# A change to a kernel

A Trainium2 kernel in Tile for eight cores. Each change is traced through the code before it is run; then its result is given, and at the end why.

## The inputs

From the reference program:

~~~python
kernel_name = 'mk_conv_attn_hybrid_d2_conv_nhwc768_r4_42ea50'
~~~

The reference program's inputs, by name, type and shape, before any split over the cores:

~~~text
x: bfloat16 [8, 16, 16, 192]
L0_conv_n1_w: bfloat16 [192]
L0_conv_n1_b: bfloat16 [192]
L0_conv_qkv_w: bfloat16 [192, 576]
L0_conv_qkv_b: bfloat16 [576]
L0_conv_proj_w: bfloat16 [192, 192]
L0_conv_proj_b: bfloat16 [192]
L0_conv_rel_pos_h: bfloat16 [27, 16]
L0_conv_rel_pos_w: bfloat16 [27, 16]
L0_conv_n2_w: bfloat16 [192]
L0_conv_n2_b: bfloat16 [192]
L0_conv_lin1_w: bfloat16 [192, 768]
L0_conv_lin1_b: bfloat16 [768]
L0_conv_lin2_w: bfloat16 [768, 192]
L0_conv_lin2_b: bfloat16 [192]
L1_attn_W_qkv: bfloat16 [192, 576]
L1_attn_b_qkv: bfloat16 [576]
L1_attn_W_out: bfloat16 [192, 192]
L1_attn_b_out: bfloat16 [192]
L1_ffn_phi: bfloat16 [4, 256, 192]
L1_ffn_w1: bfloat16 [4, 192, 768]
L1_ffn_b1: bfloat16 [4, 768]
L1_ffn_w2: bfloat16 [4, 768, 192]
L1_ffn_b2: bfloat16 [4, 192]
~~~

## The kernel

This version passes the check below.

~~~python
from contextlib import ExitStack
import numpy as np
import ml_dtypes
from concourse import mybir
from concourse.kernels.custom_comms.operand import DstId, remote_transfer
from concourse.libnrt import PhysicalAddress, get_dma_mask_from_physical, logical_to_physical_core_id
BF = mybir.dt.bfloat16
F32 = mybir.dt.float32
AF = mybir.ActivationFunctionType
OP = mybir.AluOpType
AX = mybir.AxisListType
NEG = -1.0e30
def input_shard_spec():
    return {"x": (("core_a", "core_b", "hbm"), None, None, None)}
def _pads():
    head = [(kh, kw) for kh in range(2) for kw in range(2)]
    rest = [(kh, kw) for kh in range(14) for kw in range(14) if not (kh < 2 and kw < 2)]
    return head + rest
def _const_main():
    ident = np.eye(128, dtype=np.float32)
    blkh = np.zeros((128, 128), np.float32)
    blkw = np.zeros((128, 128), np.float32)
    for j in range(4):
        for c in range(16):
            blkh[32 * j + c, 32 * j + c] = 0.25
        for w in range(4):
            blkw[32 * j + 16 + w, 32 * j + 14 + w] = 1.0
    keys = []
    for r in range(14):
        for c in range(14):
            keys.append(("A", r, c))
    for r in range(16):
        for c in (14, 15):
            keys.append(("B" if r < 14 else "D", r % 14, c % 14))
    for r in (14, 15):
        for c in range(14):
            keys.append(("C", r % 14, c))
    for kh, kw in _pads():
        keys.append(("P", kh, kw))
    ow = np.zeros((32, 452), np.float32)
    for i, (w, kh, kw) in enumerate(keys):
        ow[kw, i] = 1.0
        ow[18, i] = 1.0
        valid = {
            "A": w == "A",
            "B": w == "B" or (w == "P" and kw >= 2),
            "C": w == "C" or (w == "P" and kh >= 2),
            "D": w == "D" or (w == "P" and (kh >= 2 or kw >= 2)),
        }
        for wi, wn in enumerate("ABCD"):
            if not valid[wn]:
                ow[14 + wi, i] = NEG
    ow = np.tile(ow, (4, 1))
    cm = np.where(np.arange(128)[None, :] <= np.arange(128)[:, None], 0.0, NEG)
    cmx = np.concatenate([cm, np.zeros((128, 128)), cm, cm.T, np.zeros((128, 128)), cm.T], 1)
    sel = np.zeros((128, 196), np.float32)
    for q in range(14):
        for k in range(14):
            sel[q - k + 13, q * 14 + k] = 1.0
    return np.concatenate([ident, blkh, blkw, sel, ow, cmx], 1).astype(ml_dtypes.bfloat16)
def _const_rows():
    tok = np.zeros((19, 256), np.float32)
    for i in range(256):
        r, c = divmod(i, 16)
        tok[0, i] = 1
        tok[1 + r % 14, i] = 1
        tok[15 + (0 if r < 14 and c < 14 else 1 if r < 14 else 2 if c < 14 else 3), i] = 1
    pad = np.zeros((19, 196), np.float32)
    for i, (kh, kw) in enumerate(_pads()):
        pad[0, i] = 1
        pad[1 + kh, i] = 1
    wq = np.zeros((19, 12, 32), np.float32)
    wk = np.zeros((19, 12, 32), np.float32)
    for w in range(4):
        wq[15 + w, :, 16 + w] = 1
    for kh in range(14):
        wk[1 + kh, :, 16 + kh] = 1
    return np.concatenate([tok, pad, wq.reshape(19, 384), wk.reshape(19, 384)], 1).astype(ml_dtypes.bfloat16)
def kernel(tc, ins, outs):
    nc = tc.nc
    V, S, G, T = nc.vector, nc.scalar, nc.gpsimd, nc.tensor
    out = outs[0]
    cmain = nc.inline_tensor(_const_main(), name="cmain")
    crows = nc.inline_tensor(_const_rows(), name="crows")
    with tc.sbuf_pool(name="sb", bufs=1) as sb:
        x_sb = sb.tile([128, 2, 192], BF, name="x_sb")
        wqkv = sb.tile([115, 2, 576], BF, name="wqkv")
        CW = 128 * 3 + 452 + 768 + 196
        cb = sb.tile([128, CW], BF, name="cb")
        r1 = sb.tile([115, 256 + 196 + 768], BF, name="r1")
        aff = sb.tile([96, 4, 2], BF, name="aff")
        rel_raw = sb.tile([27, 2, 16], BF, name="rel_raw")
        wz = sb.tile([128, 512], BF, name="wz")
        ident = cb[:, 0:128]
        blkh = cb[:, 128:256]
        blkw = cb[:, 256:384]
        selc = cb[0:27, 384:580]
        ow = cb[:, 580:1032]
        cmx = cb[:, 1032:1416]
        cmxT = cb[:, 1416:1800]
        hT1 = r1[:, 0:256]
        cpad = r1[:, 256:452]
        wq1 = r1[:, 452:836]
        wk1 = r1[:, 836:1220]
        def zero(eng, ap):
            eng.memset(ap.bitcast(F32), 0.0)
        nc.sync.dma_start(out=x_sb[:], in_=ins["x"][:, :, :, :].rearrange("b h w d -> (b h w) d").rearrange("(p t) d -> p t d", t=2))
        nc.scalar.dma_start(out=wqkv[0:96, :, :], in_=ins["L0_conv_qkv_w"][:, :].rearrange("(k p) n -> p k n", p=96))
        nc.sync.dma_start(out=cb[:, 0:580], in_=cmain[:, 0:580])
        nc.scalar.dma_start(out=r1[96:115, :], in_=crows[:, :])
        S.preload_act_table_set("natural_log_exp_and_others")
        affn = ("L0_conv_n1_w", "L0_conv_n1_b", "L0_conv_n2_w", "L0_conv_n2_b")
        aff32 = sb.tile([96, 4, 2], F32, name="aff32")
        for i, n in enumerate(affn[0:2]):
            nc.gpsimd.dma_start(out=aff32[:, i, :], in_=ins[n][:].rearrange("(k p) -> p k", p=96), allow_slow_non_contiguous=True)
        wqk0 = sb.tile([96, 2, 12, 32], BF, name="wqk0")
        rel_rep = sb.tile([27, 2, 4, 32], BF, name="rel_rep")
        epsb = sb.tile([128, 2], F32, name="epsb")
        th = sb.tile([128, 14, 128], BF, name="th")
        tw = sb.tile([128, 14, 128], BF, name="tw")
        vs = sb.tile([128, 4, 12, 32], BF, name="vs")
        ngA = sb.tile([98, 3, 2, 4, 32], BF, name="ngA")
        ngB = sb.tile([128, 3, 160], BF, name="ngB")
        qh = sb.tile([128, 3, 260], BF, name="qh")
        rw = sb.tile([128, 3, 260], BF, name="rw")
        ones32 = sb.tile([128, 32], BF, name="ones32")
        onesr = sb.tile([128, 128], BF, name="onesr")
        wqk0f = wqk0[:]
        wsrc = wqkv[:].rearrange("p k (s n c) -> p k s n c", s=3, n=12)
        wq1h = wq1.rearrange("p (n c) -> p n c", n=12)
        wk1h = wk1.rearrange("p (n c) -> p n c", n=12)
        zero(V, wqkv[96:115, 1, :])
        zero(V, wz[:])
        V.memset(epsb[:], 1e-5)
        nc.sync.dma_start(out=wqkv[96:97, 1, :], in_=ins["L0_conv_qkv_b"][:].rearrange("(o n) -> o n", o=1))
        nc.sync.dma_start(out=rel_raw[:, 0, :], in_=ins["L0_conv_rel_pos_h"][:, :])
        nc.sync.dma_start(out=rel_raw[:, 1, :], in_=ins["L0_conv_rel_pos_w"][:, :])
        nc.sync.dma_start(out=cb[:, 580:CW], in_=cmain[:, 580:CW])
        zero(V, wqk0[:].rearrange("p a b c -> p (a b c)"))
        zero(V, r1[0:96, 452:1220])
        with tc.manual_schedule(engines={mybir.EngineType.Pool}):
            G.memset(rel_rep[:], 0.0)
            G.memset(qh[:, :, 256:260], 0.0)
            G.memset(rw[:, :, 256:260], 0.0)
            zero(G, ngA[:].rearrange("p a b c d -> p (a b c d)"))
            zero(G, ngB[:].rearrange("p a b -> p (a b)"))
            G.memset(ones32[:], 1.0)
            G.memset(onesr[:], 1.0)
            G.tensor_copy(out=th[:].rearrange("p a b -> p (a b)").bitcast(F32).rearrange("p (a b) -> p a b", a=14), in_=blkh.bitcast(F32).unsqueeze(1).to_broadcast([128, 14, 64]))
            G.tensor_copy(out=rel_rep[:, :, :, 0:16], in_=rel_raw[:].unsqueeze(2).to_broadcast([27, 2, 4, 16]))
            G.tensor_copy(out=tw[:].rearrange("p a b -> p (a b)").bitcast(F32).rearrange("p (a b) -> p a b", a=14), in_=blkw.bitcast(F32).unsqueeze(1).to_broadcast([128, 14, 64]))
            zero(G, vs[:].rearrange("p a b c -> p (a b c)"))
            G.memset(vs[:, :, :, 16:17], 1.0)
        def ln_stats(src, t, w):
            st, mv, rs = w
            V.bn_stats(out=st[:, t, :], in_=src[:, t, :])
            V.bn_aggr(out=mv[:, t, :], in_=st[:, t, :])
            S.activation(out=rs[:, t:t + 1], in_=mv[:, t, 1:2], func=AF.Ln, bias=epsb[:, 0:1])
            S.activation(out=rs[:, t:t + 1], in_=rs[:, t:t + 1], func=AF.Exp, scale=-0.5)
        def ln_apply(src, dst, t, w):
            st, mv, rs = w
            V.tensor_scalar(out=dst[:, t, :], in0=src[:, t, :], scalar1=mv[:, t, 0:1], scalar2=rs[:, t:t + 1], op0=OP.subtract, op1=OP.mult)
        def ln_tiles(nm):
            return (sb.tile([128, 2, 6], F32, name=f"st_{nm}"), sb.tile([128, 2, 2], F32, name=f"mv_{nm}"), sb.tile([128, 2], F32, name=f"rs_{nm}"))
        ALL = {mybir.EngineType.PE, mybir.EngineType.Pool, mybir.EngineType.Activation, mybir.EngineType.DVE}
        with tc.psum_pool(name="ps1", bufs=1) as ps, tc.manual_schedule(engines=ALL) as _, ExitStack() as later:
            def bank(tag, n, dt=F32, cols=None):
                return ps.tile([128, cols or (512 if dt == F32 else 1024)], dt, name=f"ps_{tag}", tag=tag, bufs=n)
            def pair():
                return ps.tile([128, 2, 512], F32, name="ps_sc", tag="sc", bufs=2)
            p = pair()
            for _ in range(8):
                T.matmul(p[:, 0, 0:512], lhsT=wz[:, 0:128], rhs=wz[:], start=True, stop=True)
            st1_, mv1_, rs1_ = ln_tiles("ln1")
            xc1 = sb.tile([128, 2, 192], BF, name="xc1")
            dl1 = sb.tile([128, 2, 128], BF, name="dl1")
            for t in range(2):
                V.bn_stats(out=st1_[:, t, :], in_=x_sb[:, t, :])
            for t in range(2):
                V.bn_aggr(out=mv1_[:, t, :], in_=st1_[:, t, :])
            S.activation(out=rs1_[:], in_=mv1_[:, :, 1], func=AF.Ln, bias=epsb[:, 0:1])
            S.activation(out=rs1_[:], in_=rs1_[:], func=AF.Exp, scale=-0.5)
            for t in range(2):
                V.tensor_scalar(out=xc1[:, t, :], in0=x_sb[:, t, :], scalar1=mv1_[:, t, 0:1], scalar2=None, op0=OP.subtract)
            V.tensor_copy(out=wqk0f[:, 1, :, 0:16], in_=wsrc[0:96, 0, 1, :, :])
            for t in range(2):
                V.tensor_scalar(out=dl1[:, t, :], in0=ident, scalar1=rs1_[:, t:t + 1], scalar2=None, op0=OP.mult)
            hT0 = sb.tile([96, 256], BF, name="hT0")
            tps = [bank("st", 3), bank("st", 3)]
            for t in range(2):
                for k in range(2):
                    T.matmul(tps[k][0:96, t * 128:(t + 1) * 128], lhsT=xc1[:, t, k * 96:(k + 1) * 96], rhs=dl1[:, t, :], start=True, stop=True)
            S.copy(out=wqk0f[:, 0, :, 0:16], in_=wsrc[0:96, 0, 0, :, :])
            S.copy(out=wq1h[0:97, :, 0:16], in_=wsrc[0:97, 1, 0, :, :])
            V.tensor_copy(out=wk1h[0:97, :, 0:16], in_=wsrc[0:97, 1, 1, :, :])
            S.activation(out=hT0[:].rearrange("c (p t) -> c t p", t=2), in_=tps[0][0:96, 0:256].rearrange("c (t p) -> c t p", t=2), func=AF.Identity, scale=aff32[:, 0, 0:1], bias=aff32[:, 1, 0:1])
            V.tensor_scalar(out=hT1[0:96, :].rearrange("c (p t) -> c t p", t=2), in0=tps[1][0:96, 0:256].rearrange("c (t p) -> c t p", t=2), scalar1=aff32[:, 0, 1:2], scalar2=aff32[:, 1, 1:2], op0=OP.mult, op1=OP.add)
            rps = []
            for i in range(2):
                p = pair()
                T.matmul(p[:, 0, 0:196], lhsT=rel_rep[:, i, :, :].rearrange("p j c -> p (j c)"), rhs=selc, start=True, stop=True)
                rps.append(p)
            def tabs(js, which=(0, 1)):
                for (tab, off), p, cp in [(((th, 16), (tw, 0))[i], rps[i], (S.copy, V.tensor_copy)[i]) for i in which]:
                    for j in js:
                        cp(
                            out=tab[32 * j:32 * j + 16, :, 32 * j + off:32 * j + off + 14],
                            in_=p[32 * j:32 * j + 16, 0, 0:196].rearrange("p (a b) -> p a b", a=14),
                        )
            qs = sb.tile([128, 3, 256], BF, name="qs")
            kS = sb.tile([128, 3, 452], BF, name="kS")
            tabs((0, 1), (0,))
            tabs((0,), (1,))
            for g in range(3):
                p = bank("st", 3)
                T.matmul(p[:, 0:256], lhsT=wqk0f[:, 0, 4 * g:4 * g + 4, :].rearrange("p a b -> p (a b)"), rhs=hT0[:], start=True, stop=False)
                T.matmul(p[:, 0:256], lhsT=wq1[:, g * 128:(g + 1) * 128], rhs=hT1, start=False, stop=True)
                (V.tensor_copy if g == 1 else S.copy)(out=qs[:, g, :], in_=p[:, 0:256])
                if g == 1:
                    tabs((2, 3), (0,))
                    tabs((1, 2, 3), (1,))
            def permute_out(dst, src, eng):
                sv = src.rearrange("p (r c) -> p r c", r=16)
                eng(out=dst[:, 0:196].rearrange("p (r c) -> p r c", r=14), in_=sv[:, 0:14, 0:14])
                eng(out=dst[:, 196:228].rearrange("p (r c) -> p r c", r=16), in_=sv[:, :, 14:16])
                eng(out=dst[:, 228:256].rearrange("p (r c) -> p r c", r=2), in_=sv[:, 14:16, 0:14])
            def kproj(g):
                p = bank("st", 3)
                T.matmul(p[:, 0:256], lhsT=wqk0f[:, 1, 4 * g:4 * g + 4, :].rearrange("p a b -> p (a b)"), rhs=hT0[:], start=True, stop=False)
                T.matmul(p[:, 0:256], lhsT=wk1[:, g * 128:(g + 1) * 128], rhs=hT1, start=False, stop=True)
                permute_out(kS[:, g, 0:256], p[:, 0:256], V.tensor_copy if g == 0 else S.copy)
            qsv = qs[:].rearrange("p g (r c) -> p g r c", r=16)
            kproj(0)
            for hb in range(2):
                pv = pair()[:, 0, 0:384].rearrange("p (r g c) -> p r g c", r=8, g=3)
                for r in range(8):
                    R = hb * 8 + r
                    T.matmul(pv[:, r, :, :], lhsT=th[:, R % 14, :], rhs=qsv[:, :, R, :], start=True, stop=True)
                pg = pv.transpose([0, 2, 1, 3])
                na = 8 if hb == 0 else 6
                cp = S.copy
                cp(out=qh[:, :, hb * 112:hb * 112 + na * 14].rearrange("p g (r c) -> p g r c", c=14), in_=pg[:, :, 0:na, 0:14])
                cp(out=qh[:, :, 196 + hb * 16:196 + hb * 16 + 16].rearrange("p g (r c) -> p g r c", c=2), in_=pg[:, :, :, 14:16])
                if hb == 1:
                    cp(out=qh[:, :, 228:256].rearrange("p g (r c) -> p g r c", c=14), in_=pg[:, :, 6:8, 0:14])
            for hb in range(2):
                pv = bank("st", 3)[:, 0:384].rearrange("p (w g r) -> p w g r", w=8, g=3)
                for w_ in range(8):
                    W = hb * 8 + w_
                    T.matmul(pv[:, w_, :, :], lhsT=tw[:, W % 14, :], rhs=qsv[:, :, :, W], start=True, stop=True)
                pg = pv.transpose([0, 2, 3, 1])
                nw = 8 if hb == 0 else 6
                cp = V.tensor_copy if hb == 0 else S.copy
                cp(out=rw[:, :, 0:196].rearrange("p g (r c) -> p g r c", c=14)[:, :, :, hb * 8:hb * 8 + nw], in_=pg[:, :, 0:14, 0:nw])
                cp(out=rw[:, :, 228:256].rearrange("p g (r c) -> p g r c", c=14)[:, :, :, hb * 8:hb * 8 + nw], in_=pg[:, :, 14:16, 0:nw])
                if hb == 1:
                    cp(out=rw[:, :, 196:228].rearrange("p g (r c) -> p g r c", c=2), in_=pg[:, :, :, 6:8])
            later.enter_context(tc.manual_schedule(engines={mybir.EngineType.PE, mybir.EngineType.Pool}))
            def kpads():
                for gs in ((0, 1), (2,)):
                    p = bank("st", 3)
                    for n_, g in enumerate(gs):
                        T.matmul(p[:, n_ * 196:n_ * 196 + 196], lhsT=wk1[96:115, g * 128:(g + 1) * 128], rhs=cpad[96:115, :], start=True, stop=True)
                    S.copy(out=kS[:, gs[0]:gs[-1] + 1, 256:452], in_=p[:, 0:196 * len(gs)].rearrange("p (g n) -> p g n", n=196))
            hp0 = sb.tile([96, 256], BF, name="hp0")
            hp1 = sb.tile([97, 256], BF, name="hp1")
            permute_out(hp0[:], hT0[:], G.tensor_copy)
            permute_out(hp1[:], hT1[0:97, :], G.tensor_copy)
            wp = sb.tile([128, 3, 192], BF, name="wp")
            zero(G, wp[:].rearrange("p a b -> p (a b)"))
            for j in range(4):
                nc.sync.dma_start(
                    out=wp[32 * j:32 * j + 16, :, :],
                    in_=ins["L0_conv_proj_w"][:, :].rearrange("(g j c) n -> j c g n", j=4, c=16)[j],
                )
            nc.sync.dma_start(out=wp[16:17, 0, :], in_=ins["L0_conv_proj_b"][:].rearrange("(o n) -> o n", o=1))
            for i, n in enumerate(affn[2:4]):
                nc.sync.dma_start(out=aff[:, 2 + i, :], in_=ins[n][:].rearrange("(k p) -> p k", p=96), allow_slow_non_contiguous=True)
            G.tensor_copy(out=aff32[:, 2:4, :], in_=aff[:, 2:4, :])
            hT2 = sb.tile([97, 2, 256], BF, name="hT2")
            G.memset(hT2[96:97, 1, :], 1.0)
            hT3 = sb.tile([97, 2, 256], BF, name="hT3")
            G.memset(hT3[96:97, 1, :], 1.0)
            v1s = sb.tile([128, 2, 3, 128], BF, name="v1s")
            G.memset(v1s[:, :, :, 64:128], 1.0)
            slT = sb.tile([128, 2, 1024], BF, name="slT")
            zero(G, slT[96:128, :, :].rearrange("p a b -> p (a b)"))
            G.memset(slT[96:97, 1, :], 1.0)
            ys = sb.tile([128, 8, 193], BF, name="ys")
            G.memset(ys[:, :, 192:193], 1.0)
            wl1 = sb.tile([97, 2, 768], BF, name="wl1")
            nc.sync.dma_start(out=wl1[0:96, :, :], in_=ins["L0_conv_lin1_w"][:, :].rearrange("(k p) n -> p k n", p=96))
            nc.sync.dma_start(out=wl1[96:97, 1, :], in_=ins["L0_conv_lin1_b"][:].rearrange("(o n) -> o n", o=1))
            wl2 = sb.tile([128, 6, 192], BF, name="wl2")
            nc.sync.dma_start(out=wl2[:], in_=ins["L0_conv_lin2_w"][:, :].rearrange("(k p) n -> p k n", p=128))
            phin = sb.tile([128, 8, 192], BF, name="phin")
            nc.sync.dma_start(out=phin[:], in_=ins["L1_ffn_phi"][:, :, :].rearrange("e s d -> (e s) d").rearrange("(i p) d -> p i d", p=128))
            bb = sb.tile([128, 6, 192], BF, name="bb")
            brow = sb.tile([97, 2, 192], BF, name="brow")
            nc.sync.dma_start(out=brow[96:97, 0, :], in_=ins["L0_conv_lin2_b"][:].rearrange("(o n) -> o n", o=1))
            wa1 = sb.tile([97, 2, 576], BF, name="wa1")
            nc.sync.dma_start(out=wa1[0:96, :, :], in_=ins["L1_attn_W_qkv"][:, :].rearrange("(k p) n -> p k n", p=96))
            nc.sync.dma_start(out=wa1[96:97, 1, :], in_=ins["L1_attn_b_qkv"][:].rearrange("(o n) -> o n", o=1))
            wo1 = sb.tile([96, 2, 192], BF, name="wo1")
            nc.sync.dma_start(out=wo1[:], in_=ins["L1_attn_W_out"][:, :].rearrange("(h p) n -> p h n", p=96))
            nc.sync.dma_start(out=brow[96:97, 1, :], in_=ins["L1_attn_b_out"][:].rearrange("(o n) -> o n", o=1))
            nc.sync.dma_start(out=bb[:, 2:6, :], in_=ins["L1_ffn_b2"][:, :].partition_broadcast(128))
            w1 = sb.tile([128, 4, 2, 768], BF, name="w1")
            zero(G, w1[96:128, :, :, :].rearrange("p a b c -> p (a b c)"))
            for e in range(4):
                nc.sync.dma_start(out=w1[0:96, e, :, :], in_=ins["L1_ffn_w1"][e, :, :].rearrange("(k p) n -> p k n", p=96))
            nc.sync.dma_start(out=w1[96:97, :, 1, :], in_=ins["L1_ffn_b1"][:, :].rearrange("(o e) n -> o e n", o=1))
            w2 = sb.tile([128, 4, 6, 192], BF, name="w2")
            for e in range(4):
                nc.sync.dma_start(out=w2[:, e, :, :], in_=ins["L1_ffn_w2"][e, :, :].rearrange("(m p) n -> p m n", p=128))
            phT = sb.tile([128, 2, 1024], BF, name="phT")
            zero(G, phT[96:128, :, :].rearrange("p a b -> p (a b)"))
            hT4 = sb.tile([128, 2, 256], BF, name="hT4")
            zero(G, hT4[96:128, :, :].rearrange("p a b -> p (a b)"))
            every = sb.tile([128, 7, 384], BF, name="every")
            G.memset(every[:], 0.0)
            wv0 = wqkv[0:96, 0, 384:576]
            wv1 = wqkv[0:97, 1, 384:576]
            def vproj(tls):
                for tl in tls:
                    p = bank("st", 3)
                    nr = 98 if tl == 0 else 128
                    if tl == 1:
                        for u in range(2):
                            T.matmul(p[:, u * 192:(u + 1) * 192], lhsT=r1[96:115, 196 + 128 * u:324 + 128 * u], rhs=wqkv[96:115, 1, 384:576], start=True, stop=True)
                    for u, lo, hi in ((0, 0, 98), (1, 98, 196)) if tl == 0 else ((0, 196, 256),):
                        po = p[0:hi - lo, u * 192:(u + 1) * 192]
                        T.matmul(po, lhsT=hp0[:, lo:hi], rhs=wv0, start=True, stop=False)
                        T.matmul(po, lhsT=hp1[:, lo:hi], rhs=wv1, start=False, stop=True)
                    for u in range(2):
                        S.copy(out=vs[0:nr, 2 * tl + u, :, 0:16], in_=p[0:nr, u * 192:(u + 1) * 192].rearrange("p (n c) -> p n c", n=12))
            def warm(p, n):
                for _ in range(n):
                    T.matmul(p, lhsT=wz[:, 0:128], rhs=wz[:], start=True, stop=True)
            rw2 = sb.tile([128, 3, 256], BF, name="rw2")
            otn = sb.tile([128, 3, 256], BF, name="otn")
            B32 = [slice(32 * j, 32 * j + 32) for j in range(4)]
            def s_a(g, jps):
                pp = {jp: pair() for jp in jps}
                js = [2 * jp + u for jp in jps for u in range(2)]
                for t in range(2):
                    for st_, (lq, rk) in enumerate(((qh, None), (rw, ow))):
                        for j in js:
                            T.matmul(pp[j // 2][0:98, j % 2, t * 196:(t + 1) * 196], lhsT=lq[B32[j], g, t * 98:(t + 1) * 98],
                                     rhs=kS[B32[j], g, 0:196] if rk is None else rk[B32[j], 0:196], start=st_ == 0, stop=st_ == 1)
                for jp in jps:
                    V.tensor_reduce(out=ngA[:, g, :, 2 * jp:2 * jp + 2, 18].rearrange("p t j -> p j t"),
                                    in_=pp[jp][0:98, :, 0:392].rearrange("p j (t n) -> p j t n", t=2), axis=AX.X, op=OP.max, negate=True)
            def s_b(g):
                p = pair()
                for st_, (lq, rk) in enumerate(((qh, None), (rw, ow))):
                    for j in (0, 2, 1, 3):
                        hf = slice(64 * (j % 2), 64 * (j % 2) + 64)
                        T.matmul(p[hf, j // 2, 0:256], lhsT=lq[B32[j], g, 196:260],
                                 rhs=kS[B32[j], g, 196:452] if rk is None else rk[B32[j], 196:452], start=st_ == 0, stop=st_ == 1)
                V.tensor_reduce(out=ngB[:, g, 50:115:64], in_=p[:, :, 0:256], axis=AX.X, op=OP.max, negate=True)
            def maxrow(g):
                p = bank("st", 3)
                T.matmul(p[:, 0:256], lhsT=ident, rhs=rw[:, g, 0:256], start=True, stop=False, skip_group_check=True)
                for t in range(2):
                    T.matmul(p[:, t * 98:(t + 1) * 98], lhsT=ngA[:, g, t, :, :].rearrange("p j c -> p (j c)"), rhs=ident[0:98, 0:98], start=False, stop=False, skip_group_check=True)
                T.matmul(p[:, 196:256], lhsT=ngB[:, g, 32:160], rhs=ident[:, 0:60], start=False, stop=False, skip_group_check=True)
                T.matmul(p[:, 196:256], lhsT=ngB[:, g, 0:128], rhs=ident[:, 64:124], start=False, stop=True, skip_group_check=True)
                (V.tensor_copy if g == 2 else S.copy)(out=rw2[:, g, :], in_=p[:, 0:256])
            pts = {}
            def s_t(g, jps):
                js = [2 * jp + u for jp in jps for u in range(2)]
                if len(js) == 4:
                    pq = [pair(), pair()]
                    pp = {j: pq[j // 2][:, j % 2, :] for j in js}
                else:
                    pp = {j: bank("st", 3)[:] for j in js}
                for lo, k0, q0, nq in ((0, 0, 0, 196), (196, 98, 0, 196), (392, 196, 196, 60), (452, 324, 196, 60)):
                    for st_, (lk, rq) in enumerate(((None, qh), (ow, rw2))):
                        for j in js:
                            T.matmul(pp[j][:, lo:lo + nq], lhsT=kS[B32[j], g, k0:k0 + 128] if lk is None else lk[B32[j], k0:k0 + 128],
                                     rhs=rq[B32[j], g, q0:q0 + nq], start=st_ == 0, stop=st_ == 1)
                for j in js:
                    pt = sb.tile([128, 512], BF, name="pt", tag="pt", bufs=8)
                    S.activation(out=pt[:], in_=pp[j], func=AF.Exp)
                    pts[g, j] = pt
            avp = {}
            def av(g, js=(0, 1, 2, 3)):
                if g not in avp:
                    avp[g] = bank("st", 3) if g == 1 else bank("mo", 1)
                p = avp[g]
                for base in (0, 256):
                    for kc in range(2):
                        for j in js:
                            lt = vs[0:98, kc, 4 * g + j, :] if base == 0 else ones32[0:98, :]
                            T.matmul(p[B32[j], base:base + 196], lhsT=lt, rhs=pts[g, j][0:98, kc * 196:(kc + 1) * 196], start=kc == 0, stop=kc == 1, tile_position=(0, 32 * j))
                    for kc in range(2):
                        for j in js:
                            lt = vs[:, 2 + kc, 4 * g + j, :] if base == 0 else ones32[:, :]
                            T.matmul(p[B32[j], base + 196:base + 256], lhsT=lt, rhs=pts[g, j][:, 392 + kc * 60:392 + (kc + 1) * 60], start=kc == 0, stop=kc == 1, tile_position=(0, 32 * j))
            def norm(g):
                p = avp[g]
                rz = sb.tile([128, 256], F32, name="rz", tag="rz", bufs=2)
                S.activation(out=rz[:], in_=p[:, 256:512], func=AF.Ln)
                S.activation(out=rz[:], in_=rz[:], func=AF.Exp, scale=-1.0)
                ov = otn[:, g, :].rearrange("p (r c) -> p r c", r=16)
                for lo, hi, r0, r1_, c0, c1 in ((0, 196, 0, 14, 0, 14), (196, 228, 0, 16, 14, 16), (228, 256, 14, 16, 0, 14)):
                    V.tensor_tensor(
                        out=ov[:, r0:r1_, c0:c1],
                        in0=p[:, lo:hi].rearrange("p (r c) -> p r c", r=r1_ - r0),
                        in1=rz[:, lo:hi].rearrange("p (r c) -> p r c", r=r1_ - r0),
                        op=OP.mult,
                    )
            pw = bank("mo", 1)[:, 0:512]
            s_a(0, (0, 1))
            kpads()
            kproj(1)
            kproj(2)
            warm(pw, 2)
            s_b(0)
            vproj((0,))
            s_a(1, (0,))
            maxrow(0)
            s_a(1, (1,))
            warm(pw, 1)
            s_t(0, (0,))
            s_b(1)
            s_t(0, (1,))
            s_a(2, (0,))
            maxrow(1)
            s_a(2, (1,))
            vproj((1,))
            s_b(2)
            s_t(1, (0,))
            av(0)
            maxrow(2)
            s_t(1, (1,))
            norm(0)
            s_t(2, (0, 1))
            av(1)
            norm(1)
            av(2)
            norm(2)
        LNEXP = "natural_log_exp_and_others"
        mine = sb.tile([128, 2, 192], BF, name="mine")
        h4 = sb.tile([128, 2, 192], BF, name="h4")
        t3 = sb.tile([128, 2, 192], F32, name="t3")
        with tc.manual_schedule(engines=ALL), tc.psum_pool(name="ps2", bufs=1, reuse_waits="tile") as ps:
            def bk(dt=F32, tag="pb", n=3):
                return ps.tile([128, 512 if dt == F32 else 1024], dt, name=tag, tag=tag, bufs=n)
            def sbk(dt=F32):
                return bk(dt, "S", 3)
            R = [bk(F32, "R", 2)[:, 0:192] for _ in range(2)]
            def acc(t, lhsT, rhs, start=False):
                T.matmul(R[t], lhsT=lhsT, rhs=rhs, start=start, stop=True, skip_group_check=True)
            def ln(nm):
                st, mv, rs = ln_tiles(nm)
                for t in range(2):
                    V.bn_stats(out=st[:, t, :], in_=R[t])
                for t in range(2):
                    V.bn_aggr(out=mv[:, t, :], in_=st[:, t, :])
                S.activation(out=rs[:], in_=mv[:, :, 1], func=AF.Ln, bias=epsb[:, 0:1])
                S.activation(out=rs[:], in_=rs[:], func=AF.Exp, scale=-0.5)
                xc = sb.tile([128, 2, 192], BF, name=f"xc_{nm}")
                for t in range(2):
                    V.tensor_scalar(out=xc[:, t, :], in0=R[t], scalar1=mv[:, t, 0:1], scalar2=None, op0=OP.subtract)
                return xc, rs
            def to_T(dst, w, affine=None, nat=True):
                xc, rs = w
                def nv(a):
                    return a.rearrange("c (p t) -> c t p", t=2) if nat else a
                def tv(a):
                    return a.rearrange("c (t p) -> c t p", t=2) if nat else a
                tps = [bk(), bk()]
                dl = sb.tile([128, 2, 128], BF, name="dl", tag="dl", bufs=3)
                for t in range(2):
                    V.tensor_scalar(out=dl[:, t, :], in0=ident, scalar1=rs[:, t:t + 1], scalar2=None, op0=OP.mult)
                    for k in range(2):
                        T.matmul(tps[k][0:96, t * 128:(t + 1) * 128], lhsT=xc[:, t, k * 96:(k + 1) * 96], rhs=dl[:, t, :], start=True, stop=True)
                for k in range(2):
                    i_, o_ = tv(tps[k][0:96, 0:256]), nv(dst[0:96, k, :])
                    if affine is not None:
                        a, b = affine
                        if k == 1:
                            S.activation(out=o_, in_=i_, func=AF.Identity, scale=aff32[:, a, k:k + 1], bias=aff32[:, b, k:k + 1])
                        else:
                            V.tensor_scalar(out=o_, in0=i_, scalar1=aff32[:, a, k:k + 1], scalar2=aff32[:, b, k:k + 1], op0=OP.mult, op1=OP.add)
                    else:
                        (S.copy if k == 0 else V.tensor_copy)(out=o_, in_=i_)
            for t in range(2):
                acc(t, ident, x_sb[:, t, :], start=True)
            php = [sbk(BF), sbk(BF)]
            for k in range(2):
                for i in range(8):
                    T.transpose(out=php[k][0:96, i * 128:(i + 1) * 128], in_=phin[:, i, k * 96:(k + 1) * 96], identity=ident)
            pw = bk()[:, 0:512]
            for g in range(3):
                for t in range(2):
                    acc(t, otn[:, g, t::2], wp[:, g, :])
            w = ln("ln2")
            S.preload_act_table_set("gelu_and_others")
            warm(pw, 5)
            to_T(hT2, w, (2, 3), nat=False)
            for k in range(2):
                V.tensor_copy(out=phT[0:96, k, :], in_=php[k][0:96, :])
            gT = sb.tile([128, 6, 256], BF, name="gT")
            for mp in range(3):
                p = bk()
                for mm in range(2):
                    m = 2 * mp + mm
                    o = p[:, mm * 256:(mm + 1) * 256]
                    T.matmul(o, lhsT=wl1[0:96, 0, m * 128:(m + 1) * 128], rhs=hT2[0:96, 0, :], start=True, stop=False)
                    T.matmul(o, lhsT=wl1[0:97, 1, m * 128:(m + 1) * 128], rhs=hT2[0:97, 1, :], start=False, stop=True)
                S.activation(out=gT[:, 2 * mp:2 * mp + 2, :].rearrange("p a b -> p (a b)"), in_=p[:], func=AF.Gelu)
            S.preload_act_table_set(LNEXP)
            for t in range(2):
                acc(t, hT2[96:97, 1, 0:128], brow[96:97, 0, :])
            for m in range(6):
                for t in range(2):
                    acc(t, gT[:, m, t * 128:(t + 1) * 128], wl2[:, m, :])
            w = ln("ln3")
            warm(bk()[:, 0:512], 3)
            def blk2(p):
                return p[:, 0:512].rearrange("p (b n) -> p b n", b=4)[:, 0:3:2, :]
            Sp = [sbk() for _ in range(3)]
            for h in range(3):
                T.matmul(Sp[h][:, 0:384], lhsT=ident, rhs=cmx, start=True, stop=False, skip_group_check=True)
            to_T(hT3, w)
            qk = sb.tile([128, 4, 256], BF, name="qk")
            qTs = [qk[0:64, 0, :], qk[64:128, 0, :], qk[0:64, 2, :]]
            kTs = [qk[0:64, 1, :], qk[64:128, 1, :], qk[0:64, 3, :]]
            ng1 = sb.tile([128, 3, 2], BF, name="ng1")
            ot1 = sb.tile([96, 2, 256], BF, name="ot1")
            on1 = sb.tile([128, 2, 3, 64], BF, name="on1")
            rz1 = sb.tile([128, 2, 3], F32, name="rz1")
            for c, (off, rows, sc) in enumerate(((0, 128, 0.125), (192, 128, 1.0), (128, 64, 0.125), (320, 64, 1.0))):
                p = bk()
                T.matmul(p[0:rows, 0:256], lhsT=wa1[0:96, 0, off:off + rows], rhs=hT3[0:96, 0, :], start=True, stop=False)
                T.matmul(p[0:rows, 0:256], lhsT=wa1[0:97, 1, off:off + rows], rhs=hT3[0:97, 1, :], start=False, stop=True)
                if c != 1:
                    S.activation(out=qk[0:rows, c, :], in_=p[0:rows, 0:256], func=AF.Copy, scale=sc)
                else:
                    V.tensor_copy(out=qk[0:rows, c, :], in_=p[0:rows, 0:256])
            def s1(hs):
                for h in hs:
                    T.matmul(Sp[h][:, 0:128], lhsT=qTs[h][:, 0:128], rhs=kTs[h][:, 0:128], start=False, stop=False, skip_group_check=True)
                for h in hs:
                    T.matmul(Sp[h][:, 128:384], lhsT=qTs[h][:, 128:256], rhs=kTs[h][:, 0:256], start=False, stop=True, skip_group_check=True)
                for h in hs:
                    V.tensor_reduce(out=ng1[:, h, 0:1], in_=Sp[h][:, 0:128], axis=AX.X, op=OP.max, negate=True)
                    V.tensor_reduce(out=ng1[:, h, 1:2], in_=Sp[h][:, 128:384], axis=AX.X, op=OP.max, negate=True)
            sts, pt1s = {}, {}
            def st1a(hs):
                for h in hs:
                    sts[h] = bk() if h < 2 else sbk()
                    T.matmul(blk2(sts[h]), lhsT=ident, rhs=cmxT[:, 0:128].unsqueeze(1).to_broadcast([128, 2, 128]), start=True, stop=False, skip_group_check=True)
                for h in hs:
                    T.matmul(sts[h][:, 0:256], lhsT=kTs[h][:, 0:128], rhs=qTs[h][:, 0:256], start=False, stop=False, skip_group_check=True)
                for h in hs:
                    T.matmul(sts[h][:, 256:384], lhsT=kTs[h][:, 128:256], rhs=qTs[h][:, 128:256], start=False, stop=False, skip_group_check=True)
            def st1b(h):
                p = sts[h]
                T.matmul(p[:, 0:128], lhsT=ng1[:, h, 0:1].to_broadcast([128, 128]), rhs=ident, start=False, stop=False, skip_group_check=True)
                T.matmul(p[:, 128:384].rearrange("p (b n) -> p b n", b=2), lhsT=ng1[:, h, 1:2].to_broadcast([128, 128]), rhs=ident.unsqueeze(1).to_broadcast([128, 2, 128]), start=False, stop=True, skip_group_check=True)
                pt1s[h] = sb.tile([128, 384], BF, name="pt1", tag="pt1", bufs=3)
                S.activation(out=pt1s[h][:], in_=p[:, 0:384], func=AF.Exp)
            def av1(h):
                pt1 = pt1s[h]
                T.matmul(op1[:, 0, h, :], lhsT=pt1[:, 0:128], rhs=v1s[:, 0, h, 0:65], start=True, stop=True, skip_group_check=True)
                T.matmul(op1[:, 1, h, :], lhsT=pt1[:, 128:256], rhs=v1s[:, 0, h, 0:65], start=True, stop=False, skip_group_check=True)
                T.matmul(op1[:, 1, h, :], lhsT=pt1[:, 256:384], rhs=v1s[:, 1, h, 0:65], start=False, stop=True, skip_group_check=True)
            s1((0, 1))
            st1a((0, 1))
            s1((2,))
            st1b(0)
            p = bk()
            for t in range(2):
                po = p[:, t * 192:(t + 1) * 192]
                T.matmul(po, lhsT=hT3[0:96, 0, t * 128:(t + 1) * 128], rhs=wa1[0:96, 0, 384:576], start=True, stop=False)
                T.matmul(po, lhsT=hT3[0:97, 1, t * 128:(t + 1) * 128], rhs=wa1[0:97, 1, 384:576], start=False, stop=True)
            V.tensor_copy(out=v1s[:, :, :, 0:64], in_=p[:, 0:384].rearrange("p (t h c) -> p t h c", t=2, h=3))
            st1b(1)
            st1a((2,))
            st1b(2)
            op1 = sbk()[:, 0:390].rearrange("p (t h c) -> p t h c", t=2, h=3)
            pw = bk()
            av1(0)
            av1(1)
            warm(pw[:, 0:512], 1)
            av1(2)
            for t in range(2):
                acc(t, hT3[96:97, 1, 0:128], brow[96:97, 1, :])
            warm(pw[:, 0:512], 2)
            tps = [bk(BF), bk(BF)]
            V.reciprocal(out=rz1[:], in_=op1[:, :, :, 64])
            for t in range(2):
                V.tensor_tensor(out=on1[:, t, :, :], in0=op1[:, t, :, 0:64], in1=rz1[:, t, :].unsqueeze(2).to_broadcast([128, 3, 64]), op=OP.mult)
                for k in range(2):
                    T.transpose(out=tps[k][0:96, t * 128:(t + 1) * 128], in_=on1[:, t, :, :].rearrange("p h c -> p (h c)")[:, k * 96:(k + 1) * 96], identity=ident)
            warm(pw[:, 0:512], 2)
            S.copy(out=ot1[:, 0, :], in_=tps[0][0:96, 0:256])
            V.tensor_copy(out=ot1[:, 1, :], in_=tps[1][0:96, 0:256])
            for k in range(2):
                for t in range(2):
                    acc(t, ot1[:, k, t::2], wo1[:, k, :])
            w = ln("ln4")
            warm(bk()[:, 0:512], 5)
            for t in range(2):
                S.copy(out=t3[:, t, :], in_=R[t])
            to_T(hT4, w, nat=False)
            for t in range(2):
                G.tensor_scalar(out=h4[:, t, :], in0=w[0][:, t, :], scalar1=w[1][:, t:t + 1], scalar2=None, op0=OP.mult)
        with tc.manual_schedule(engines=ALL), tc.psum_pool(name="ps3", bufs=1, reuse_waits="tile") as ps:
            def lbk():
                return ps.tile([128, 512], F32, name="L", tag="L", bufs=4)
            def wb(dt=F32):
                return ps.tile([128, 512 if dt == F32 else 1024], dt, name="wb", tag="wb", bufs=4)
            Lx = [lbk() for _ in range(4)]
            L = [Lx[1], Lx[2], Lx[3], Lx[0]]
            ngc = sb.tile([128, 8], F32, name="ngc")
            zd = sb.tile([128, 8], F32, name="zd")
            rzd = sb.tile([128, 8], F32, name="rzd")
            ed = sb.tile([128, 8, 256], BF, name="ed")
            dg = sb.tile([128, 8, 128], BF, name="dg")
            dn = sb.tile([128, 4, 2, 256], BF, name="dn")
            nrow = sb.tile([128, 256], BF, name="nrow")
            mx = sb.tile([128, 2, 512], BF, name="mx")
            ec = sb.tile([128, 8, 256], BF, name="ec")
            g4 = sb.tile([128, 4, 6, 256], BF, name="g4")
            def lg(e):
                for ii in range(2):
                    i = 2 * e + ii
                    o = L[e][:, ii * 256:(ii + 1) * 256]
                    for k in range(2):
                        T.matmul(o, lhsT=phT[:, k, i * 128:(i + 1) * 128], rhs=hT4[:, k, :], start=(ii == 0 and k == 0), stop=(ii == 1 and k == 1), skip_group_check=True)
            def cmax(e):
                V.tensor_reduce(out=ngc[:, 2 * e:2 * e + 2], in_=L[e][:].rearrange("p (i n) -> p i n", i=2), axis=AX.X, op=OP.max, negate=True)
            def dexp(e):
                for ii in range(2):
                    i = 2 * e + ii
                    S.activation(out=ed[:, i, :], in_=L[e][:, ii * 256:(ii + 1) * 256], func=AF.Exp, bias=ngc[:, i:i + 1], accum_out=zd[:, i:i + 1])
            def recip(e, eng):
                V.reciprocal(out=rzd[:, 2 * e:2 * e + 2], in_=zd[:, 2 * e:2 * e + 2])
                for ii in range(2):
                    i = 2 * e + ii
                    eng.tensor_scalar(out=dg[:, i, :], in0=ident, scalar1=rzd[:, i:i + 1], scalar2=None, op0=OP.mult)
            dps, sls = {}, {}
            def disp(e):
                dps[e] = p = wb()
                for t in range(2):
                    for ii in range(2):
                        i = 2 * e + ii
                        T.matmul(p[:, t * 256 + ii * 128:t * 256 + (ii + 1) * 128], lhsT=ed[:, i, t * 128:(t + 1) * 128], rhs=dg[:, i, :], start=True, stop=True)
            def dnev(e, eng):
                eng(out=dn[:, e, :, :].rearrange("p t n -> p (t n)"), in_=dps[e][:])
            def slots(e):
                sls[e] = p = wb()
                for k in range(2):
                    for t in range(2):
                        T.matmul(p[0:96, k * 256:(k + 1) * 256], lhsT=h4[:, t, k * 96:(k + 1) * 96], rhs=dn[:, e, t, :], start=t == 0, stop=t == 1)
            def slev(e):
                V.tensor_copy(out=slT[0:96, :, e * 256:(e + 1) * 256], in_=sls[e][0:96, :].rearrange("p (k n) -> p k n", k=2))
            def moe1(e, mps=(0, 1, 2)):
                for mp in mps:
                    p = wb()
                    for mm in range(2):
                        m = 2 * mp + mm
                        for k in range(2):
                            T.matmul(p[:, mm * 256:(mm + 1) * 256], lhsT=w1[:, e, k, m * 128:(m + 1) * 128], rhs=slT[:, k, e * 256:(e + 1) * 256], start=k == 0, stop=k == 1)
                    S.activation(out=g4[:, e, 2 * mp:2 * mp + 2, :].rearrange("p a b -> p (a b)"), in_=p[:], func=AF.Gelu_apprx_tanh)
            def moe2(e):
                for p, iis in (((wb(), (0, 1)),) if e < 3 else ((wb(), (0,)), (wb(), (1,)))):
                    for ii in iis:
                        for m in range(6):
                            T.matmul(p[:, ii * 192:(ii + 1) * 192], lhsT=g4[:, e, m, ii * 128:(ii + 1) * 128], rhs=w2[:, e, m, :], start=m == 0, stop=m == 5)
                    n = len(iis)
                    V.tensor_tensor(out=ys[:, 2 * e + iis[0]:2 * e + iis[0] + n, 0:192], in0=p[:, iis[0] * 192:(iis[0] + n) * 192].rearrange("p (i d) -> p i d", i=n), in1=bb[:, 2 + e, :].unsqueeze(1).to_broadcast([128, n, 192]), op=OP.add)
            VC = V.tensor_copy
            mxf = sb.tile([128, 512], BF, name="mxf")
            for e in range(4):
                lg(e)
            cmax(0)
            dexp(0)
            cmax(1)
            dexp(1)
            cmax(2)
            dexp(2)
            recip(0, V)
            pw = wb()
            warm(pw[:, 0:512], 3)
            disp(0)
            warm(pw[:, 0:512], 3)
            cmax(3)
            dexp(3)
            S.preload_act_table_set("gelu_apprx_tanh_and_others")
            recip(1, G)
            dnev(0, VC)
            slots(0)
            disp(1)
            recip(2, G)
            slev(0)
            moe1(0, (0, 1))
            dnev(1, VC)
            slots(1)
            recip(3, G)
            disp(2)
            dnev(2, VC)
            slev(1)
            moe1(0, (2,))
            S.copy(out=mx[:, 0, :], in_=L[0][:])
            slots(2)
            disp(3)
            slev(2)
            dnev(3, VC)
            moe1(1)
            S.copy(out=mx[:, 1, :], in_=L[2][:])
            slots(3)
            slev(3)
            moe1(2)
            for u in range(2):
                V.tensor_tensor(out=mx[:, u, :], in0=L[2 * u + 1][:], in1=mx[:, u, :], op=OP.max)
            V.tensor_tensor(out=mxf[:], in0=mx[:, 0, :], in1=mx[:, 1, :], op=OP.max)
            V.tensor_tensor(out=mxf[:, 0:256], in0=mxf[:, 0:256], in1=mxf[:, 256:512], op=OP.max)
            moe1(3)
            S.preload_act_table_set(LNEXP)
            pbf = wb(BF)
            for t in range(2):
                T.transpose(out=pbf[:, t * 128:(t + 1) * 128], in_=mxf[:, t * 128:(t + 1) * 128], identity=ident)
            ngr = sb.tile([128, 2], BF, name="ngr")
            V.tensor_reduce(out=ngr[:], in_=pbf[:, 0:256].rearrange("p (t n) -> p t n", t=2), axis=AX.X, op=OP.max, negate=True)
            pr = wb()
            for t in range(2):
                T.matmul(pr[:, t * 128:(t + 1) * 128], lhsT=ngr[:, t:t + 1].to_broadcast([128, 128]), rhs=ident, start=True, stop=True)
            VC(out=nrow[:], in_=pr[:, 0:256])
            moe2(0)
            for b in range(4):
                q = slice(32 * b, 32 * b + 1)
                T.matmul(L[b][:].rearrange("p (i n) -> p i n", i=2), lhsT=onesr[q, :], rhs=nrow[q, :].unsqueeze(1).to_broadcast([1, 2, 256]), start=False, stop=True, skip_group_check=True, tile_position=(32 * b, 0))
            for b in range(4):
                S.activation(out=ec[:, 2 * b:2 * b + 2, :].rearrange("p a b -> p (a b)"), in_=L[b][:], func=AF.Exp)
            moe2(1)
            moe2(2)
            ob = [lbk(), lbk()]
            def comb(i, ts=(0, 1)):
                for t in ts:
                    n = 193 if i < 4 else 192
                    T.matmul(ob[t][:, 0:n], lhsT=ec[:, i, t * 128:(t + 1) * 128], rhs=ys[:, i, 0:n], start=i == 0, stop=i == 7, skip_group_check=True)
            for i in range(4):
                comb(i)
            for t in range(2):
                for i in range(4, 8):
                    T.matmul(ob[t][:, 192:193], lhsT=ec[:, i, t * 128:(t + 1) * 128], rhs=ones32[:, 0:1], start=False, stop=False, skip_group_check=True)
            rzc = sb.tile([128, 2], F32, name="rzc")
            for t in range(2):
                V.reciprocal(out=rzc[:, t:t + 1], in_=ob[t][:, 192:193])
            moe2(3)
            for i in range(4, 6):
                comb(i)
            comb(6)
            comb(7)
            for t in range(2):
                V.scalar_tensor_tensor(out=mine[:, t, :], in0=ob[t][:, 0:192], scalar=rzc[:, t:t + 1], in1=t3[:, t, :], op0=OP.mult, op1=OP.add)
        mflat = mine[:].rearrange("p t d -> p (t d)")
        of = out[:, :, :, :].rearrange("b h w d -> b (h w) d").rearrange("b (p t) d -> p b (t d)", t=2)
        with tc.collective(replica_groups=[list(range(8))], shared_outs=[every[:]], sems=1) as cc:
            (recv,) = cc.sems
            for arm in tc.SwitchCoreId([mybir.EngineType.Pool]):
                me = arm.logical % 8
                first = arm.logical - me
                def phys(r):
                    return logical_to_physical_core_id(first + r, arm.node_id_4, trn_type="TRN2")
                def mask(r):
                    return get_dma_mask_from_physical(phys(r), phys(0))
                if me == 0:
                    cc.wait_entry_barrier(synchronizes=[every[:]])
                    cc.wait_inc(recv, sum(bin(mask(r)).count("1") for r in range(1, 8)), acquire=[every[:]])
                else:
                    pa = PhysicalAddress.from_phys(phys(0))
                    cc.remote_dma_fused([
                        remote_transfer(
                            dst_ids=[DstId(rid=pa.rid, pnc=pa.pnc)],
                            dma_engine_mask=mask(me),
                            remote_sem=recv.sem,
                            src=mflat,
                            dst=every[:, me - 1, :],
                        )
                    ])
        ev = every[:]
        nc.scalar.dma_start(out=of[:, 0:1], in_=mine[:].rearrange("p t d -> p (t d)").unsqueeze(1))
        nc.sync.dma_start(out=of[:, 1:5], in_=ev[:, 0:4])
        nc.scalar.dma_start(out=of[:, 5:8], in_=ev[:, 4:7])
~~~

## The check

Each version is built for the chip and then run in the instruction-level simulator with its race detector on. The run must end, and the outputs must be finite and agree with the reference within bounds. A version can fail by a data race, a semaphore race, a deadlock, NaN or inf, wrong values, a read of memory that it has not written, or a refusal by the build. The simulator fills memory that was never written with NaN and refuses most reads of bytes that still belong to an earlier tile. Tile gives a tile its slot at its first write; tiles of one tag take their slots in the order in which the code first writes them, while other ready work may be reordered; a deadlock over slots is found when the kernel is built.

## Change 1, to the kernel above

~~~diff
--- before.py
+++ after.py
@@ -1,4 +1,3 @@
-from contextlib import ExitStack
 import numpy as np
 import ml_dtypes
 from concourse import mybir
@@ -163,7 +162,7 @@
         def ln_tiles(nm):
             return (sb.tile([128, 2, 6], F32, name=f"st_{nm}"), sb.tile([128, 2, 2], F32, name=f"mv_{nm}"), sb.tile([128, 2], F32, name=f"rs_{nm}"))
         ALL = {mybir.EngineType.PE, mybir.EngineType.Pool, mybir.EngineType.Activation, mybir.EngineType.DVE}
-        with tc.psum_pool(name="ps1", bufs=1) as ps, tc.manual_schedule(engines=ALL) as _, ExitStack() as later:
+        with tc.psum_pool(name="ps1", bufs=1) as ps, tc.manual_schedule(engines=ALL):
             def bank(tag, n, dt=F32, cols=None):
                 return ps.tile([128, cols or (512 if dt == F32 else 1024)], dt, name=f"ps_{tag}", tag=tag, bufs=n)
             def pair():
@@ -255,9 +254,8 @@
                 cp(out=rw[:, :, 228:256].rearrange("p g (r c) -> p g r c", c=14)[:, :, :, hb * 8:hb * 8 + nw], in_=pg[:, :, 14:16, 0:nw])
                 if hb == 1:
                     cp(out=rw[:, :, 196:228].rearrange("p g (r c) -> p g r c", c=2), in_=pg[:, :, :, 6:8])
-            later.enter_context(tc.manual_schedule(engines={mybir.EngineType.PE, mybir.EngineType.Pool}))
-            def kpads():
-                for gs in ((0, 1), (2,)):
+            def kpads(*gss):
+                for gs in gss:
                     p = bank("st", 3)
                     for n_, g in enumerate(gs):
                         T.matmul(p[:, n_ * 196:n_ * 196 + 196], lhsT=wk1[96:115, g * 128:(g + 1) * 128], rhs=cpad[96:115, :], start=True, stop=True)
@@ -352,7 +350,7 @@
                     V.tensor_reduce(out=ngA[:, g, :, 2 * jp:2 * jp + 2, 18].rearrange("p t j -> p j t"),
                                     in_=pp[jp][0:98, :, 0:392].rearrange("p j (t n) -> p j t n", t=2), axis=AX.X, op=OP.max, negate=True)
             def s_b(g):
-                p = pair()
+                p = bank("mo", 1)[:].rearrange("p (j n) -> p j n", j=2)
                 for st_, (lq, rk) in enumerate(((qh, None), (rw, ow))):
                     for j in (0, 2, 1, 3):
                         hf = slice(64 * (j % 2), 64 * (j % 2) + 64)
@@ -360,7 +358,7 @@
                                  rhs=kS[B32[j], g, 196:452] if rk is None else rk[B32[j], 196:452], start=st_ == 0, stop=st_ == 1)
                 V.tensor_reduce(out=ngB[:, g, 50:115:64], in_=p[:, :, 0:256], axis=AX.X, op=OP.max, negate=True)
             def maxrow(g):
-                p = bank("st", 3)
+                p = bank("st", 3) if g == 0 else bank("mo", 1)
                 T.matmul(p[:, 0:256], lhsT=ident, rhs=rw[:, g, 0:256], start=True, stop=False, skip_group_check=True)
                 for t in range(2):
                     T.matmul(p[:, t * 98:(t + 1) * 98], lhsT=ngA[:, g, t, :, :].rearrange("p j c -> p (j c)"), rhs=ident[0:98, 0:98], start=False, stop=False, skip_group_check=True)
@@ -370,9 +368,9 @@
             pts = {}
             def s_t(g, jps):
                 js = [2 * jp + u for jp in jps for u in range(2)]
-                if len(js) == 4:
-                    pq = [pair(), pair()]
-                    pp = {j: pq[j // 2][:, j % 2, :] for j in js}
+                if (g, jps[0]) in ((1, 0), (1, 1), (2, 1)):
+                    pq = pair()
+                    pp = {j: pq[:, j % 2, :] for j in js}
                 else:
                     pp = {j: bank("st", 3)[:] for j in js}
                 for lo, k0, q0, nq in ((0, 0, 0, 196), (196, 98, 0, 196), (392, 196, 196, 60), (452, 324, 196, 60)):
@@ -381,13 +379,13 @@
                             T.matmul(pp[j][:, lo:lo + nq], lhsT=kS[B32[j], g, k0:k0 + 128] if lk is None else lk[B32[j], k0:k0 + 128],
                                      rhs=rq[B32[j], g, q0:q0 + nq], start=st_ == 0, stop=st_ == 1)
                 for j in js:
-                    pt = sb.tile([128, 512], BF, name="pt", tag="pt", bufs=8)
+                    pt = sb.tile([128, 512], BF, name="pt", tag="pt", bufs=12)
                     S.activation(out=pt[:], in_=pp[j], func=AF.Exp)
                     pts[g, j] = pt
             avp = {}
             def av(g, js=(0, 1, 2, 3)):
                 if g not in avp:
-                    avp[g] = bank("st", 3) if g == 1 else bank("mo", 1)
+                    avp[g] = bank("st", 3) if g == 0 else pair()[:, 0, :] if g == 1 else bank("mo", 1)
                 p = avp[g]
                 for base in (0, 256):
                     for kc in range(2):
@@ -411,32 +409,31 @@
                         in1=rz[:, lo:hi].rearrange("p (r c) -> p r c", r=r1_ - r0),
                         op=OP.mult,
                     )
-            pw = bank("mo", 1)[:, 0:512]
             s_a(0, (0, 1))
-            kpads()
             kproj(1)
+            kpads((0, 1))
             kproj(2)
-            warm(pw, 2)
+            kpads((2,))
             s_b(0)
+            s_a(1, (0,))
             vproj((0,))
-            s_a(1, (0,))
+            s_a(1, (1,))
             maxrow(0)
-            s_a(1, (1,))
-            warm(pw, 1)
+            vproj((1,))
+            s_b(1)
             s_t(0, (0,))
-            s_b(1)
+            s_a(2, (0,))
+            s_a(2, (1,))
+            maxrow(1)
             s_t(0, (1,))
-            s_a(2, (0,))
-            maxrow(1)
-            s_a(2, (1,))
-            vproj((1,))
             s_b(2)
             s_t(1, (0,))
+            s_t(1, (1,))
+            maxrow(2)
             av(0)
-            maxrow(2)
-            s_t(1, (1,))
             norm(0)
-            s_t(2, (0, 1))
+            s_t(2, (0,))
+            s_t(2, (1,))
             av(1)
             norm(1)
             av(2)
~~~

### Trace

1. The hunks, in order.
 - The `ExitStack` import and `later.enter_context(...)` go; the outer `manual_schedule(engines=ALL)` alone covers the `ps1` part.
 - `kpads(*gss)` takes its groups as arguments: tag "st", `kS[:, g, 256:452]`.
 - `s_b` takes `bank("mo", 1)` viewed as [128, 2, 256], in place of a pair of two banks.
 - `maxrow` takes "st" for g = 0 and "mo" otherwise.
 - `s_t` takes a pair for (1,0), (1,1), (2,1) and otherwise two "st" banks.
 - Tag "pt" goes from 8 to 12 slots.
 - `av(0)` takes "st", `av(1)` half a pair, `av(2)` "mo".
 - The call order changes, and the `warm(pw, ...)` tile and calls go.

2. Names. `later` and `pw` have no remaining use in the `ps1` block; the later pools assign their own `pw`. `as _` is dropped, and `for _ in range(8)` binds its own. PSUM is unchanged: sc 2 x 2 banks, st 3, mo 1, which is 8 banks. "pt" grows by 4 x 1024 B = 4 KiB per partition. The large tiles (`w1` 12288 B, `w2` 9216 B, `every` 5376 B and the rest) come to roughly 125 to 130 KiB, far below 208 KiB.

3. Do the new slots form a cycle, with ACT and DVE also held in program order? A cycle needs a tile whose last accessor is written after the first write of the tile that reuses its slot.
 - On "mo": `s_b(0)` ends at its `tensor_reduce`; `s_b(1)` follows, then `maxrow(1)` ending at `S.copy`, `s_b(2)`, `maxrow(2)` ending at `V.tensor_copy`, then `av(2)`. Each reader is written before the next writer.
 - On "st": `s_t(0,(0,))` takes two banks and its two Exp calls close them inside the call. `av(0)` takes one, read by `norm(0)` directly after; `s_t(2,(0,))` takes the next two.
 - On "sc": `s_a(2,(1,))` is reduced within its call; `s_t(1,(0,))` and `s_t(1,(1,))` take one pair each; `s_t(2,(1,))` one; `av(1)` one, read by `norm(1)`.
 Every wait points backward in program order, so no cycle appears.

4. Are data written before their reads?
 - `kproj(1)` writes `kS[:,1,0:256]`, and `kpads((0, 1))` writes 256:452 for g = 0 and 1, ahead of `s_b(0)` and `s_a(1, ...)`. `kpads((2,))` gives a slice 2:3 and 196 columns, matching its destination.
 - `maxrow(0)` follows `s_a(0)` and `s_b(0)`; `maxrow(1)` follows both `s_a(1)` calls and `s_b(1)`; `maxrow(2)` follows `s_a(2)` and `s_b(2)`. Each `s_t(g)` comes after its `maxrow(g)`, except `s_t(1, ...)`, to be placed: `maxrow(1)` stands before `s_t(0,(1,))`, ahead of `s_t(1,(0,))`. `s_t(2, ...)` stands after `maxrow(2)`.
 - Both `vproj` calls precede `av(0)`. Twelve `pt` slots hold all 12 (g, j) tiles. These reads are covered.

5. Shapes in `av(1)`: `pair()[:, 0, :]` is [128, 512], and `p[B32[j], base:base + 196]` with base 256 ends at 452, plus `base + 196:base + 256` ending at 512. It stays in one bank. In `s_t`, `pq[:, j % 2, :]` for jps (1,) gives j = 2 and 3 the banks 0 and 1, one bank per j.

6. `s_b`. The loop is `for j in (0, 2, 1, 3)` with output `p[hf, j // 2, 0:256]`. Before, `j // 2` chose a bank. Now the view is `[:].rearrange("p (j n) -> p j n", j=2)`, so it chooses columns 0:256 or 256:512 (bytes 0 to 1023 or 1024 to 2047) of the same 2 KiB bank. First trips, st_ = 0:
 - j = 0: lhsT and rhs in partitions 0:32, output partitions 0:64, columns 0:256, start.
 - j = 2: operands in partitions 64:96, output partitions 0:64, columns 256:512, start.
 - j = 1: operands 32:64, output 64:128, columns 0:256, start.
 - j = 3: operands 96:128, output 64:128, columns 256:512, start.
 Then st_ = 1 repeats the four with start False.

7. Does queue order on TensorE make j = 0 and j = 2 safe? K is 32, so j = 0 is row tile 0 and j = 2 is row tile 64, and both write quadrants 0 and 1 of one bank. The Trainium skill's PSUM page says that two TensorE writes from different row tiles of one tiling mode into one bank and quadrant raise `PSUM_COLLISION`, and that software has to synchronise them. Its TensorE page adds that matmuls in distinct row groups run concurrently, starting about 4 ns apart. Disjoint columns do not help, because the bank is a single RAM. Tile gives two TensorE instructions only queue order, and no semaphore stands between these matmuls. The pair j = 1 and j = 3 (row tiles 32 and 96, quadrants 2 and 3) meets the same condition, as do both pairs at st_ = 1, for every g.

8. Is that arrangement found elsewhere in the kernel? `s_a` gives each j its own bank through `pp[j // 2][..., j % 2, ...]`; `s_t` gives each j its own bank; the `onesr` matmuls with `tile_position=(32 * b, 0)` go to four `L[b]` banks. `av` shares a bank among column tiles 32j, all with row position 0. So `s_b` is the only place that puts disjoint row tiles of one tiling mode on one bank and quadrant.

9. The same lines have a second effect. The start of j = 2 clears the written-bits of the whole bank over quadrants 0 and 1 while the group of j = 0 is open, with no `skip_group_check`. At st_ = 1, j = 0 then overwrites its q·k part with rw·ow alone; j = 1 suffers likewise from j = 3. Is the output wrong from this? `ngB` only supplies the softmax shift, and `rw2` adds one value per query, which the ones-sum in `av` divides out. With moderate logits the final values can remain right. A group check might object to the second open group; the printed lines do not show how it behaves.

10. Ranking. Slots, shapes and moved reads close. The collapse of `s_b` onto one bank is met first, at `s_b(0)`, j = 0 against j = 2: concurrent row tiles writing the same bank and quadrants with nothing ordering them. The lost partial sum comes from the same instructions but mostly cancels in the normalisation. The forecast is a PSUM bank conflict reported as a race, with a group-check refusal as the nearest alternative and a pass possible if neither is checked.

Verdict before the run: it fails with a data race (chance of passing: 24 in 100).

### Result

The version failed with a data race.

~~~text
concourse.bass_interp.WorkerRaceCondition: Worker process crashed during simulation: 1 (exit code 1), 2 (exit code 1), 3 (exit code 1), 4 (exit code 1), 5 (exit code 1), 6 (exit code 1), 7 (exit code 1), 8 (exit code 1)
Worker 1 raised bass_rust.PsumBankConflict: PSUM bank conflict (core 0): PE WRITE(ps_mo_373) and the earlier PE WRITE(ps_mo_373) both use PSUM bank 7, partitions 0-31, and nothing orders them: the earlier instruction is PE instruction #156 and engine PE is only synchronized with PE instructions through #148. PSUM collision: two Tensor Engine matmuls from different row tiles (stationary operands at SBUF partitions 0 and 64, tiling mode 32x64) write the same PSUM bank quadrant (partitions 0-63 and 0-63) without ordering. The PE array runs different row tiles of one tiling mode concurrently; on t [cut]
Prior Instruction I-374 :  PE Matmult wait:S[Activation_88]>=23 out=[dt.float32@ps_mo_373_set:[[512, 64], [1, 256]]] in=[dt.bfloat16@kS_195_set+196:[[1356, 32], [1, 256]], dt.bfloat16@qh_120_set+196:[[780, 32], [1, 64]]] start_tensor_calc=True stop_tensor_calc=False tile_size=(32, 64) tile_position=(0, 0) ldweights=False  layer=timed_kernel
Current Instruction I-375 :  PE Matmult out=[dt.float32@ps_mo_373_set+256:[[512, 64], [1, 256]]] in=[dt.bfloat16@kS_195_set+86980:[[1356, 32], [1, 256]], dt.bfloat16@qh_120_set+50116:[[780, 32], [1, 64]]] start_tensor_calc=True stop_tensor_calc=False tile_size=(32, 64) tile_position=(64, 0) ldweights=False  layer=timed_kernel
Prior Instruction Traceback:
File "kernel.py", line 417, in kernel
s_b(0)
File "kernel.py", line 357, in s_b
T.matmul(p[hf, j // 2, 0:256], lhsT=lq[B32[j], g, 196:260],
~~~

## Trying a fix

Step 7 found this: I-374 is j = 0 at tile_position (0, 0), I-375 is j = 2 at (64, 0), both starting in ps_mo_373, bank 7. Restoring `pair()` gives `j // 2` two banks; column halves of one bank cannot separate these row tiles.

~~~diff
--- before.py
+++ after.py
@@ -351,5 +351,5 @@
                                     in_=pp[jp][0:98, :, 0:392].rearrange("p j (t n) -> p j t n", t=2), axis=AX.X, op=OP.max, negate=True)
             def s_b(g):
-                p = bank("mo", 1)[:].rearrange("p (j n) -> p j n", j=2)
+                p = pair()
                 for st_, (lq, rk) in enumerate(((qh, None), (rw, ow))):
                     for j in (0, 2, 1, 3):
~~~

With two banks, j = 0 and 2 separate by bank, and j = 0 and 1 by quadrant; the open groups separate too. PSUM stays at eight banks. Each `s_b` pair closes at its reduce before the second next pair is written, so no slot cycle appears. The "mo" bank still serves `maxrow(1)`, `maxrow(2)` and `av(2)`. The remaining risk is a later fault in the new order that the first collision hid. Chance of passing: 88 in 100.

The patched version passed the check.

The pass supports the cause: the conflict in `s_b` is gone, and no later fault showed in the new call order, though the patched version was not run on a chip. The patch cures the fault without an added wait of its own. It gives up the change's one-bank `s_b`, which again shares the two "sc" slots with `s_a` and `s_t`. Two single-bank tiles held at once, chosen by `j // 2`, would also separate the row tiles; the one "mo" slot cannot hold both.

## Why change 1 failed

The deciding rule is in the message and on the Trainium skill's PSUM page: matmuls of different row tiles of one tiling mode may not write one bank and quadrant unsynchronised, disjoint columns included. Before the change, `pair()` protected these lines by giving each value of `j // 2` its own bank.

A run on a chip would be affected as well: that page measured error 1004 at four or more columns per matmul.

The trace in hindsight. Steps 6 and 7 decided it, and step 8's comparison with `s_a`, `s_t` and the `onesr` matmuls holds.

Step 2's "roughly 125 to 130 KiB" counts only what it calls large tiles and is too low if read as the total: all the printed `sb` tiles, twelve `pt` slots included, sum to about 155 KiB, still under 208.

Step 9's second fault, the start of j = 2 clearing j = 0's written-bits, is absent from the patched version, which has separate banks. The run shows neither its effect on values nor how a group check would treat it, since it stopped at the first st_ = 0 pair. "With moderate logits" there was a guess. Step 3's absence of a slot cycle is settled, since the build of the failing version reached simulation; the patched version, with `s_b` back on "sc", was built and passed too.

To carry over. When a change folds outputs from two banks into column halves of one, check whether matmuls writing the same quadrants take operands from different row tiles of one tiling mode; queue order and disjoint columns do not separate those.
